# A change to a kernel

A Trainium2 kernel in Tile. Each change is traced through the code before it is run; then its result is given, and at the end why.

## The inputs

From the reference program:

~~~python
kernel_name = 'mk_conv_seq_d2_conv_nhwc64_677f05'
~~~

The reference program's inputs, by name, type and shape:

~~~text
x: float32 [4, 256, 256, 64]
L0_conv_g1: float32 [64]
L0_conv_b1: float32 [64]
L0_conv_g2: float32 [64]
L0_conv_b2: float32 [64]
L0_conv_w_te: float32 [64, 128]
L0_conv_b_te: float32 [128]
L0_conv_w_fc: float32 [256, 256]
L0_conv_b_fc: float32 [256]
L0_conv_w_tp: float32 [128, 64]
L0_conv_b_tp: float32 [64]
L0_conv_w_fe: float32 [64, 128]
L0_conv_b_fe: float32 [128]
L0_conv_w_dw: float32 [3, 3, 1, 128]
L0_conv_b_dw: float32 [128]
L0_conv_w_fp: float32 [128, 64]
L0_conv_b_fp: float32 [64]
L1_conv_w_real: float32 [64, 128, 128]
L1_conv_w_imag: float32 [64, 128, 128]
~~~

## The kernel

This version passes the check below. Parts that the changes do not touch are left out, as marked.

~~~python
from contextlib import ExitStack
from itertools import zip_longest
from types import SimpleNamespace
import numpy as np
import concourse.bass as bass
import concourse.tile as tile
from concourse import mybir
from concourse.masks import make_identity
from concourse._compat import with_exitstack
F32 = mybir.dt.float32
AF = mybir.ActivationFunctionType
ALU = mybir.AluOpType
AX = mybir.AxisListType
PSUM = bass.MemoryType.PSUM
DRAM = bass.MemoryType.DRAM
P = 128
N = 256
C = 64
HID = 128
KERNEL = 25
EPS = 1e-3
NPOS = float(N * N)
def _tables():
    n = np.arange(N)
    ang = 2.0 * np.pi * (np.outer(n, n) % N) / N
    cos, sin = np.cos(ang), np.sin(ang)
    fold = lambda m: m.reshape(2, P, -1).transpose(1, 0, 2).reshape(P, -1)
    kh = np.concatenate([np.arange(0, P, 2), np.arange(1, P, 2)])
    dh = np.concatenate([cos[:P, kh], -sin[:P, kh]], axis=1)
# ... lines 30 to 33 left out
    ihi[0] = 0.5 * cos[P, :P] / NPOS
    left = KERNEL - 1 - (KERNEL - 1) // 2
    avg = np.zeros((N, N))
    for t in range(N):
        for s in range(t - left, t - left + KERNEL):
            avg[t, min(max(s, 0), N - 1)] += 1.0 / KERNEL
    rest = np.eye(N) - avg
    fr, fi = cos[:P] @ rest, -sin[:P] @ rest
    icr, ici = 2.0 * cos[:P] / N, -2.0 * sin[:P] / N
    icr[0] *= 0.5
    taps = np.arange(9)
    dy, dx = taps // 3, taps % 3
    off_h = np.zeros((9, N))
    off_h[dy == 0, 0] = 1.0
    off_h[dy == 2, N - 1] = 1.0
    first = np.maximum(off_h, (dx == 0)[:, None])
    last = np.maximum(off_h, (dx == 2)[:, None])
    rows = off_h[:, [0, N - 1] * 4]
    edge = np.zeros((P, 2 * N + 8))
    edge[:9] = np.concatenate([first, last, rows], axis=1)
    by_parity = lambda m: np.concatenate([m[:P, 0::2], m[:P, 1::2]], axis=1)
    back = lambda m: np.concatenate([m[0::2, :P], m[1::2, :P]], axis=1)
    parts = {
        "dh": dh,
        "cw": by_parity(cos),
        "sw": by_parity(sin),
        "nsw": by_parity(-sin),
        "ci": back(cos),
        "si": back(sin),
        "nsi": back(-sin),
        "ihr": ihr,
        "ihi": ihi,
        "edge": edge,
        "f1": np.concatenate([fr, fi], axis=1),
        "f2": np.concatenate([-fi, fr], axis=1),
        "icr": icr,
        "ici": ici,
        "avgT": fold(avg.T),
    }
    cols, at = {}, 0
    for name, m in parts.items():
        cols[name] = (at, at + m.shape[1])
        at += m.shape[1]
    return np.concatenate(list(parts.values()), axis=1).astype(np.float32), cols
_TABLES, _COLS = _tables()
_L0_END = _COLS["ihi"][1]
_L1_START = _COLS["edge"][1]
@with_exitstack
def conv_seq_kernel(ctx: ExitStack, tc: tile.TileContext, a: dict, tables: bass.AP, out: bass.AP):
    nc = tc.nc
    x = a["x"]
    B = x.shape[0]
    consts = ctx.enter_context(tc.tile_pool(name="consts", bufs=1))
    psum = ctx.enter_context(tc.tile_pool(name="psum", bufs=8, space=PSUM))
    shared = ctx.enter_context(tc.tile_pool(name="shared", bufs=1))
    spill = ctx.enter_context(tc.tile_pool(name="spill", bufs=3, space=DRAM))
    spill1 = ctx.enter_context(tc.tile_pool(name="spill1", bufs=1, space=DRAM))
    def bank(name):
        return psum.tile([P, 512], F32, tag="bank", name=name)
    def column(ap):
        return ap.rearrange("(p o) -> p o", o=1)
    def row(ap):
        return ap.rearrange("(o n) -> o n", o=1)
    def const(shape, name):
        return consts.tile(shape, F32, tag=name, name=name)
    SW = 16
    x2_d = spill1.tile([B, N, N // SW, C, SW], F32, tag="x2_d", name="x2_d")
    tab = const([P, _L0_END], "tab")
    nc.sync.dma_start(tab, tables[:, :_L0_END])
    def table(name):
        return tab[:, _COLS[name][0] : _COLS[name][1]]
    halves = lambda name: table(name).rearrange("p (k n) -> p k n", k=2)
    dh, cw, sw, nsw = halves("dh"), halves("cw"), halves("sw"), halves("nsw")
    ci, si, nsi = halves("ci"), halves("si"), halves("nsi")
    ihr, ihi = table("ihr"), table("ihi")
    ident = const([P, P], "ident")
    make_identity(nc, ident)
# ... lines 111 to 126 left out
    with tc.tile_pool(name="prep", bufs=1) as prep:
        def load(shape, name, src):
            t = prep.tile(shape, F32, tag=name, name=name)
            nc.sync.dma_start(t, src)
            return t
# ... lines 132 to 141 left out
        centre = prep.tile([P, P], F32, tag="centre", name="centre")
# ... lines 143 to 146 left out
        w_teg = prep.tile([C, HID], F32, tag="w_teg", name="w_teg")
        nc.vector.tensor_scalar(w_teg, w_te, g1, None, ALU.mult)
        ps = bank("ps_teT")
        nc.tensor.matmul(ps[:, :C], w_teg, centre[:C, :C], start=True, stop=True)
        w_tegT = prep.tile([HID, C], F32, tag="w_tegT", name="w_tegT")
        nc.vector.tensor_copy(w_tegT, ps[:, :C])
        ps = bank("ps_wp")
# ... lines 154 to 158 left out
        ps = bank("ps_dc")
# ... lines 160 to 164 left out
        w_fe = prep.tile([P, HID], F32, tag="w_fe", name="w_fe")
        g2 = prep.tile([P, 1], F32, tag="g2", name="g2")
        for par in range(2):
# ... lines 168 to 178 left out
        w_feg = prep.tile([P, HID], F32, tag="w_feg", name="w_feg")
        nc.vector.tensor_scalar(w_feg, w_fe, g2, None, ALU.mult)
        ps = bank("ps_feg")
        nc.tensor.matmul(ps[:, :HID], centre, w_feg, start=True, stop=True)
        nc.vector.tensor_copy(w_feg, ps[:, :HID])
        w_dwh = prep.tile([P, 3, 4, HID], F32, tag="w_dwh", name="w_dwh")
# ... lines 185 to 187 left out
        w_mid = prep.tile([P, 3, HID], F32, tag="w_mid", name="w_mid")
        w_sum = prep.tile([P, 3, HID], F32, tag="w_sum", name="w_sum")
# ... lines 190 to 193 left out
        for dst, lo, dx in (
            (wc_main[0:C, 0], 0, 1),
            (wc_main[C:P, 0], C, 2),
            (wc_main[0:C, 1], 0, 0),
            (wc_main[C:P, 1], C, 1),
            (wc_half[0:C], 0, 2),
# ... lines 200 to 205 left out
        ps = bank("ps_b9")
# ... lines 207 to 209 left out
        b9 = prep.tile([9, HID], F32, tag="b9", name="b9")
        nc.vector.tensor_tensor(b9, b_fe9, ps[0:9, :HID], ALU.add)
        r_edge = prep.tile([9, HID], F32, tag="r_edge", name="r_edge")
        nc.vector.scalar_tensor_tensor(r_edge, b9, -1.0, w_dw, ALU.mult, ALU.mult)
        edge = load([9, 2 * N + 8], "edge", tables[0:9, _L0_END:_L1_START])
        ps = bank("ps_ec")
        nc.tensor.matmul(ps, r_edge, edge[:, 0 : 2 * N], start=True, stop=True)
        nc.vector.tensor_copy(edge_cols.rearrange("p e n -> p (e n)"), ps)
        ps = bank("ps_er")
        nc.tensor.matmul(ps[:, 0:8], r_edge, edge[:, 2 * N :], start=True, stop=True)
        nc.vector.tensor_copy(edge_rows.rearrange("p j e -> p (j e)"), ps[:, 0:8])
        ps = bank("ps_w9")
        nc.tensor.transpose(ps[:, 0:9], w_dw, ident[0:9, 0:9])
        sum9 = prep.tile([P, 1], F32, tag="sum9", name="sum9")
        nc.vector.tensor_reduce(sum9, ps[:, 0:9], AX.X, ALU.add)
        ps = bank("ps_bfe")
        nc.tensor.matmul(ps[:, 0:1], w_fe[0:C], b2, start=True, stop=True)
        bp = prep.tile([P, 1], F32, tag="bp", name="bp")
        nc.vector.tensor_scalar(bp, ps[:, 0:1], b_fe, sum9, ALU.add, ALU.mult)
        nc.vector.tensor_tensor(b_conv, bp, b_dw, ALU.add)
    def statistics(pool, src, name):
        n = src.shape[1]
        sq = shared.tile([P, n, C], F32, tag="sq", name=f"sq_{name}")
        total = pool.tile([P, n], F32, tag="total", name=f"total_{name}")
        var = pool.tile([P, n], F32, tag="var", name=f"var_{name}", bufs=3)
        squares = pool.tile([P, n], F32, tag="squares", name=f"squares_{name}")
        nc.scalar.activation(sq, src, AF.Square)
        nc.vector.tensor_reduce(total, src, AX.X, ALU.add)
        nc.vector.scalar_tensor_tensor(var, total, -1.0 / C, total, ALU.mult, ALU.mult)
        nc.vector.tensor_reduce(squares, sq, AX.X, ALU.add)
        nc.vector.scalar_tensor_tensor(var, var, C * EPS, squares, ALU.add, ALU.add)
        return var
    def scale(pool, src, dst, var, name):
        n = src.shape[1]
        rstd = pool.tile([P, n], F32, tag="rstd", name=f"rstd_{name}")
        nc.gpsimd.tensor_tensor(rstd, var, minus_half.to_broadcast([P, n]), ALU.pow)
        nc.gpsimd.tensor_tensor(dst, src, rstd.unsqueeze(2).to_broadcast([P, n, C]), ALU.mult)
    y_ds, u_ds = {}, {}
    def forward_h(pool):
        WH = 4
        NCH = P // WH
        flat = lambda t: t.rearrange("p t f w c -> p (t f w) c")
        chunks, var = {}, {}
        def load(j):
            b, q = divmod(j, NCH)
            xt = pool.tile([P, 2, 2, WH, C], F32, tag="xt", name=f"xt_{j}", bufs=3)
            for hf in range(2):
                w0 = hf * P + q * WH
                nc.sync.dma_start(
                    xt[:, :, hf],
                    x[b, :, w0 : w0 + WH, :].rearrange("(t p) w c -> p t w c", p=P),
                )
            chunks[j] = xt
        def measure(j):
            var[j] = statistics(pool, flat(chunks[j]), f"{j}")
        def norm(j):
            xt = flat(chunks[j])
            scale(pool, xt, xt, var.pop(j), f"{j}")
        def halves(j):
            xt = chunks[j]
            xb = pool.tile([P, 2, 2, WH, C], F32, tag="xb", name=f"xb_{j}", bufs=1)
            for i, op in enumerate((ALU.add, ALU.subtract)):
                nc.vector.tensor_tensor(xb[:, :, i], xt[:, :, 0], xt[:, :, 1], op)
            for i, op in enumerate((ALU.add, ALU.subtract)):
                nc.vector.tensor_tensor(xt[:, i], xb[:, 0], xb[:, 1], op)
        def transform(j):
            b, q = divmod(j, NCH)
            if q == 0:
                y_ds[b] = spill.tile([P, N, 2, C], F32, tag="y_d", name=f"y_d_{b}")
            xt = chunks.pop(j)
            yt = pool.tile([P, 2, WH, 2, C], F32, tag="yt", name=f"yt_{j}")
            for m in range(2):
                ps = bank(f"ps_y_{j}_{m}")
                for i in range(2):
                    nc.tensor.matmul(
                        ps[i * C : (i + 1) * C],
                        dh[:, m, i * C : (i + 1) * C],
                        xt[:, i].rearrange("p f w c -> p (f w c)"),
                        start=True,
                        stop=True,
                    )
                nc.scalar.copy(
                    yt[:, :, :, m, :], ps.rearrange("p (f w c) -> p f w c", f=2, c=C)
                )
            for par in range(2):
                w0 = par * P + q * WH
                nc.sync.dma_start(y_ds[b][:, w0 : w0 + WH], yt[:, par])
        return SimpleNamespace(
            load=load, measure=measure, norm=norm, halves=halves, transform=transform
        )
    def spectral(pool):
        KG, ZS = 4, 1
        NG = P // KG
        groups, per_group = {}, {}
        def load_group(j):
            b, g = divmod(j, NG)
            yb = pool.tile([P, 2, KG, 2 * C], F32, tag="yb", name=f"yb_{j}")
            for t in range(2):
                nc.sync.dma_start(
                    yb[:, t],
                    y_ds[b][g * KG : (g + 1) * KG, t * P : (t + 1) * P].rearrange(
                        "k p r c -> p k (r c)"
                    ),
                )
            groups[j] = yb
        def begin(j):
            yb = groups[j]
            blocks = [(yb, k) for k in range(KG)]
            if j % NG == 0:
                yr = pool.tile([P, 2, 2, 2 * C], F32, tag="yr", name=f"yr_{j}", bufs=1)
                nc.vector.memset(yr[:, :, :, C:], 0.0)
                nc.vector.tensor_copy(
                    yr[:, :, :, 0:C],
                    yb[:, :, 0, :].rearrange("p t (j c) -> p t j c", j=2),
                )
                blocks = [(yr, 0), (yr, 1)] + blocks[1:]
            zt = pool.tile([P, 2, 2, KG, C], F32, tag="zt", name=f"zt_{j}")
            groups[j] = zt
            per_group[j] = [blocks[i : i + 2] for i in range(0, len(blocks), 2)]
        prs = []
        for j in range(B * NG):
            slot = 0
            count = KG // 2 + (j % NG == 0)
            for i in range(count):
                prs.append({"g": j, "i": i, "n": f"{j}_{i}", "special": j % NG == 0 and i == 0})
                prs[-1]["last"] = i == count - 1
                prs[-1]["slot"] = slot
                slot += 1 if prs[-1]["special"] else 2
        def transform_full(pr):
            if pr["i"] == 0 and pr["g"] + 1 < B * NG:
                load_group(pr["g"] + 1)
            pr["blocks"] = per_group[pr["g"]][pr["i"]]
            ps = bank(f"ps_x_{pr['n']}")
            pr["todo"] = [
                (ps[:, j * N + t * P : j * N + (t + 1) * P], blk[:, t, k, :], t)
                for j, (blk, k) in enumerate(pr["blocks"])
                for t in range(2)
            ]
            pr["ps"] = ps
            for i, (dst, y, t) in enumerate(pr["todo"]):
                nc.tensor.matmul(dst, y, cw[:, t, :], start=i == 0, stop=False)
        def transform_half(pr):
            todo = pr.pop("todo")
            for i, (dst, y, t) in enumerate(todo):
                last = i == len(todo) - 1
                nc.tensor.matmul(dst[0:C], y[:, C:], sw[:, t, :], start=False, stop=last)
                nc.tensor.matmul(dst[C:], y[:, 0:C], nsw[:, t, :], start=False, stop=last)
            xs = pool.tile([P, 2, N], F32, tag="xs", name=f"xs_{pr['n']}")
            nf = len(pr["blocks"]) * N
            nc.scalar.copy(xs.rearrange("p j n -> p (j n)")[:, :nf], pr.pop("ps")[:, :nf])
            pr["xs"] = xs
            if pr["last"] and pr["g"] + 1 < B * NG:
                begin(pr["g"] + 1)
        def mix(pr):
            nf = len(pr["blocks"]) * N
            rhs = pr["xs"].rearrange("p j n -> p (j n)")[:, :nf]
            gts, res = [], []
            for half in range(2):
                cols = slice(half * HID, (half + 1) * HID)
                n = f"{pr['n']}_{half}"
                pss = [bank(f"ps_p_{n}_{r}") for r in range(2)]
                for r, ps in enumerate(pss):
                    rows = slice(r * C, (r + 1) * C)
                    nc.tensor.matmul(
                        ps[:, :nf],
                        wp[rows, cols],
                        rhs[rows],
                        start=True,
                        stop=r == 1 or not pr["special"],
                    )
                if pr["special"]:
                    nc.tensor.matmul(
                        pss[0][:, 0:1], w_fc[:, 0, cols], v_dc, start=False, stop=True
                    )
                gt = pool.tile([P, 2, 512], F32, tag=f"g{half}", name=f"g_{n}")
                nc.scalar.copy(gt[:, 1, :nf], pss[1][:, :nf])
                gts.append(gt)
                res.append(pss[0][:, :nf])
            pr["gts"], pr["nf"], pr["re"] = gts, nf, res
        def both(pr):
            nf = pr["nf"]
            for gt, re in zip(pr["gts"], pr.pop("re")):
                for i, op in enumerate((ALU.add, ALU.subtract)):
                    nc.vector.tensor_tensor(gt[:, i, :nf], re, gt[:, 1, :nf], op)
        def activate(pr):
            for half, gt in enumerate(pr["gts"]):
                g = gt[:, :, : pr["nf"]]
                nc.scalar.activation(g, g, AF.Gelu, bias=b_fc[:, half : half + 1])
        def fold(pr):
            for half, gt in enumerate(pr["gts"]):
                g = gt[:, :, : pr["nf"]]
                eng, op = ((nc.vector, ALU.add), (nc.gpsimd, ALU.subtract))[half]
                eng.tensor_tensor(g[:, 0], g[:, 0], g[:, 1], op)
            pr["d"] = [gt[:, 0] for gt in pr["gts"]]
        def project(pr):
            dr, di = pr["d"]
            ps = bank(f"ps_z_{pr['n']}")
            if pr["special"]:
                nf = N
                first = slice(0, N), slice(N, 2 * N)
                parts = (
                    ((w_tp, dr[:, first[0]]), (nw_tp, di[:, first[1]])),
                    ((w_tp, di[:, first[0]]), (w_tp, dr[:, first[1]])),
                )
                for r, terms in enumerate(parts):
                    for i, (w, d) in enumerate(terms):
                        nc.tensor.matmul(
                            ps[r * C : (r + 1) * C, :nf], w, d, start=i == 0, stop=i == 1 and r == 1
                        )
                    if r == 0:
                        nc.tensor.matmul(ps[0:C, 0:1], b_tp, at_dc, start=False, stop=True)
            else:
                nf = pr["nf"]
                for r, d in enumerate((dr, di)):
                    nc.tensor.matmul(
                        ps[r * C : (r + 1) * C, :nf], w_tp, d[:, :nf], start=True, stop=True
                    )
            zs = pool.tile([P, 512], F32, tag="zs", name=f"zs_{pr['n']}", bufs=ZS)
            nc.scalar.copy(zs[:, :nf], ps[:, :nf])
            pr["zs"] = zs[:, :nf]
        def turn(pr):
            zt, zs = groups[pr["g"]], pr["zs"]
            nf = zs.shape[1]
            ps = bank(f"ps_zt_{pr['n']}")
            for i in range(nf // P):
                nc.tensor.transpose(ps[:, i * P : (i + 1) * P], zs[:, i * P : (i + 1) * P], ident)
            nb = nf // N
            nc.scalar.copy(
                zt.rearrange("p t r k c -> p k (t r) c")[:, pr["slot"] : pr["slot"] + nb],
                ps[:, :nf].rearrange("p (j q c) -> p j q c", j=nb, c=C),
            )
        def back_w(pr):
            if not pr["last"]:
                return
            b, g = divmod(pr["g"], NG)
            if g == 0:
                u_ds[b] = spill.tile([P, N, 2, C], F32, tag="u_d", name=f"u_d_{b}")
            zt = groups.pop(pr["g"])
            ut = pool.tile([P, 2, KG, 2, C], F32, tag="ut", name=f"ut_{pr['g']}")
            pss = []
            for t in range(2):
                ps = bank(f"ps_u_{pr['g']}_{t}")
                for r, tbs in enumerate(((ci, nsi), (si, ci))):
                    for ri, tb in enumerate(tbs):
                        nc.tensor.matmul(
                            ps[:, r * KG * C : (r + 1) * KG * C],
                            tb[:, t, :],
                            zt[:, t, ri].rearrange("p k c -> p (k c)"),
                            start=ri == 0,
                            stop=ri == 1,
                        )
                pss.append(ps)
            even, odd = (ps.rearrange("p (r k c) -> p r k c", r=2, c=C) for ps in pss)
            u0, u1 = (ut[:, wt].rearrange("p k r c -> p r k c") for wt in range(2))
            nc.scalar.copy(u0, even)
            nc.vector.tensor_tensor(u1, u0, odd, ALU.subtract)
            nc.vector.tensor_tensor(u0, u0, odd, ALU.add)
            for wt in range(2):
                nc.sync.dma_start(
                    u_ds[b][g * KG : (g + 1) * KG, wt * P : (wt + 1) * P].rearrange(
                        "k p r c -> p k (r c)"
                    ),
                    ut[:, wt].rearrange("p k r c -> p k (r c)"),
                )
        def of(f):
            return lambda i: f(prs[i]) if 0 <= i < len(prs) else None
        return SimpleNamespace(
            load=load_group,
            begin=begin,
            xc=of(transform_full),
            xh=of(transform_half),
            mix=of(mix),
            both=of(both),
            activate=of(activate),
            fold=of(fold),
            project=of(project),
            turn=of(turn),
            back_w=of(back_w),
        )
    def convolution(pool):
        W = 8
        NCH = N // W
        TD, XN, FS = 4, 1, 2
        NP = W // 2
        x1s, ucs, var, xns, ts, ends, stores, gs, left = {}, {}, {}, {}, {}, {}, {}, {}, {}
        rows = lambda t: t.rearrange("p t w c -> p (t w) c")
        name = lambda j: f"c_{j[0]}_{j[1]}"
        def load_u(j):
            b, q = j
            ucs[j] = pool.tile([P, W, 2, C], F32, tag="uc", name=f"uc_{name(j)}")
            nc.sync.dma_start(ucs[j], u_ds[b][:, q * W : (q + 1) * W])
        def load_x(j):
            b, q = j
            x1s[j] = pool.tile([P, 2, W, C], F32, tag="x1", name=f"x1_{name(j)}", bufs=6)
            nc.sync.dma_start(
                x1s[j], x[b, :, q * W : (q + 1) * W, :].rearrange("(t p) w c -> p t w c", p=P)
            )
        def back_h(j):
            uc = ucs.pop(j)
            pss = [bank(f"ps_s_{name(j)}_{i}") for i in range(2)]
            for r, tb in enumerate((ihr, ihi)):
                for i in range(2):
                    nc.tensor.matmul(
                        pss[i],
                        tb[i * C : (i + 1) * C],
                        uc[i * C : (i + 1) * C, :, r, :],
                        start=r == 0,
                        stop=r == 1,
                    )
            left["s", j] = [ps.rearrange("p (w c) -> p w c", c=C) for ps in pss]
        def residual(j):
            x1, (se, so) = x1s[j], left.pop(("s", j))
            nc.vector.tensor_tensor(
                x1, x1, se.unsqueeze(1).to_broadcast([P, 2, W, C]), ALU.add
            )
            for t, op in enumerate((ALU.add, ALU.subtract)):
                nc.vector.tensor_tensor(x1[:, t], x1[:, t], so, op)
        def measure(j):
            var[j] = statistics(pool, rows(x1s[j]), name(j))
        def norm(j):
            xns[j] = pool.tile([P, 2, W, C], F32, tag="xn", name=f"xn_{name(j)}", bufs=XN)
            scale(pool, rows(x1s[j]), rows(xns[j]), var.pop(j), name(j))
        tt = pool.tile([P, NP, N + 2], F32, tag="tt", name="tt", bufs=1)
        nc.vector.memset(tt[:, :, 0 : N + 2 : N + 1], 0.0)
        def to_channels(jj):
            xn = xns.pop(jj)
            for j in range(0, NP, 2):
                ps = bank(f"ps_t_{name(jj)}_{j}")
                for i in range(2):
                    for t in range(2):
                        nc.tensor.transpose(
                            ps[:, i * N + t * P : i * N + (t + 1) * P],
                            xn[:, t, 2 * (j + i) : 2 * (j + i) + 2, :].rearrange(
                                "p w c -> p (w c)"
                            ),
                            ident,
                        )
                nc.scalar.copy(
                    tt[:, j : j + 2, 1 : N + 1], ps.rearrange("p (j h) -> p j h", j=2)
                )
        def row_sums(j):
            td = pool.tile([P, 4, NP, P], F32, tag="td", name=f"td_{name(j)}", bufs=TD)
            by_row = lambda lo: tt[:, :, lo : lo + N].rearrange("p j (i r) -> p r j i", r=2)
            for r, k in ((0, 0), (1, 3)):
                nc.vector.tensor_tensor(
                    td[:, k], by_row(0)[:, r], by_row(2)[:, r], ALU.subtract
                )
            even, odd = by_row(1)[:, 0], by_row(1)[:, 1]
            nc.vector.tensor_tensor(td[:, 1], odd, even, ALU.add)
            nc.vector.tensor_tensor(td[:, 2], odd, even, ALU.subtract)
            ts[j] = td
        def beside(j, par):
            b, q = j
            got = ((0, q - 1, NP - 1, 1), (1, q, 0, NP - 1)) if par == 0 else (
                (0, q, 1, NP - 1), (NP - 1, q + 1, 0, 1)
            )
            return [(s, ts[b, k], at, n) for s, k, at, n in got if 0 <= k < NCH]
# ... lines 567 to 595 left out
        def conv_first(j):
            gs[j] = [
                pool.tile([P, NP, N], F32, tag=f"h{par}", name=f"h_{name(j)}_{par}")
                for par in range(2)
            ]
            odd = [g[:, :, 1:N:2] for g in gs[j]]
            m1s, left["m", j] = products(j, (1, 2))
            for par, m1 in enumerate(m1s):
                nc.scalar.copy(odd[par], m1)
        def combine_first(j):
            even, odd = ([g[:, :, r:N:2] for g in gs[j]] for r in range(2))
            for par, m2 in enumerate(left.pop(("m", j))):
                nc.vector.tensor_tensor(even[par], odd[par], m2, ALU.add)
                nc.vector.tensor_tensor(odd[par], odd[par], m2, ALU.subtract)
        def conv_rest(j):
            left["r", j] = products(j, (0, 3))
        def combine_rest(j):
            for r, ms in enumerate(left.pop(("r", j))):
                for par, m in enumerate(ms):
                    g = gs[j][par][:, :, r:N:2]
                    nc.vector.tensor_tensor(g, g, m, (ALU.add, ALU.subtract)[r])
            for par, g in enumerate(gs[j]):
                lo, hi = 0, NP
                if j[1] == 0 and par == 0:
                    nc.vector.tensor_tensor(g[:, 0], g[:, 0], edge_cols[:, 0], ALU.add)
                    lo = 1
                if j[1] == NCH - 1 and par == 1:
                    hi = NP - 1
                    nc.vector.tensor_tensor(g[:, hi], g[:, hi], edge_cols[:, 1], ALU.add)
                both = g[:, lo:hi, 0 : N : N - 1]
                nc.vector.tensor_tensor(both, both, edge_rows[:, lo:hi], ALU.add)
        def activate(j):
            for g in gs[j]:
                flat = g.rearrange("p j h -> p (j h)")
                nc.scalar.activation(flat, flat, AF.Gelu, bias=b_conv)
        def finish(j, i0):
            ps = bank(f"ps_f_{name(j)}_{i0}")
            for par in range(2):
                nc.tensor.matmul(
                    ps[par * C : (par + 1) * C],
                    w_fp,
                    gs[j][par][:, i0 : i0 + 2, :].rearrange("p j h -> p (j h)"),
                    start=True,
                    stop=True,
                )
            fs = pool.tile([P, 2, 2, P], F32, tag="fs", name=f"fs_{name(j)}_{i0}", bufs=FS)
            nc.scalar.copy(fs.rearrange("p i t h -> p (i t h)"), ps)
            ends[j, i0] = fs
        def turn(j):
            left["f", j] = []
            for i0 in range(0, NP, 2):
                fs = ends.pop((j, i0))
                ps = bank(f"ps_ft_{name(j)}_{i0}")
                pv = ps.rearrange("p (t w c) -> p t w c", t=2, c=C)
                for t in range(2):
                    for i in range(2):
                        nc.tensor.transpose(
                            pv[:, t, 2 * i : 2 * i + 2, :].rearrange("p w c -> p (w c)"),
                            fs[:, i, t],
                            ident,
                        )
                left["f", j].append((i0, pv))
        def store(j):
            b, q = j
            x1 = x1s.pop(j)
            for i0, pv in left.pop(("f", j)):
                s, w0 = divmod(q * W + 2 * i0, SW)
                if s not in stores:
                    stores[s] = pool.tile([P, 2, C, SW], F32, tag="st", name=f"st_{b}_{s}")
                for t in range(2):
                    nc.vector.tensor_tensor(
                        stores[s][:, t, :, w0 : w0 + 4].rearrange("p c w -> p w c"),
                        x1[:, t, 2 * i0 : 2 * i0 + 4, :],
                        pv[:, t],
                        ALU.add,
                    )
                if w0 + 4 == SW:
                    st = stores.pop(s)
                    for t in range(2):
                        nc.sync.dma_start(x2_d[b, t * P : (t + 1) * P, s], st[:, t])
            del gs[j]
        def of(f):
            return lambda j, *args: f(j, *args) if j is not None else None
        return SimpleNamespace(
            load_u=of(load_u),
            load_x=of(load_x),
            back_h=of(back_h),
            residual=of(residual),
            measure=of(measure),
            norm=of(norm),
            to_channels=of(to_channels),
            row_sums=of(row_sums),
            first=of(conv_first),
            combine_first=of(combine_first),
            rest=of(conv_rest),
            combine_rest=of(combine_rest),
            activate=of(activate),
            finish=of(finish),
            turn=of(turn),
            store=of(store),
        )
    m_d = spill1.tile([C, P, 2, N], F32, tag="m_d", name="m_d")
    def matrices(pool):
        t1 = pool.tile([P, tables.shape[1] - _L1_START], F32, tag="t1", name="t1", bufs=1)
        nc.sync.dma_start(t1, tables[:, _L1_START:])
        def table1(name):
            return t1[:, _COLS[name][0] - _L1_START : _COLS[name][1] - _L1_START]
        f1, f2, icr, ici = (table1(k) for k in ("f1", "f2", "icr", "ici"))
        avgT = table1("avgT")
        CG = 4
        w = {}
        def load(c):
            for k, name in enumerate(("w_real", "w_imag")):
                w[k] = pool.tile([P, CG, P], F32, tag=f"w{k}", name=f"w{k}_{c}", bufs=3)
                nc.sync.dma_start(w[k], a[name][c : c + CG].rearrange("c m k -> m c k"))
        def first(c):
            ps = bank(f"ps_v_{c}")
            nc.tensor.matmul(ps, w[0][:, c % CG, :], f1, start=True, stop=False)
            nc.tensor.matmul(ps, w[1][:, c % CG, :], f2, start=False, stop=True)
            vs = pool.tile([P, 2, N], F32, tag="vs", name=f"vs_{c}", bufs=4)
            nc.scalar.copy(vs.rearrange("p r n -> p (r n)"), ps)
            return c, vs
        def second(c, vs):
# ... lines 719 to 728 left out
            mt = pool.tile([P, 2, N], F32, tag="mt", name=f"mt_{c}", bufs=3)
# ... lines 730 to 740 left out
    CG = 8
    CM, CO = 2, 2
    BH = max(1, B // 2)
    b_fp = const([P, C], "b_fp")
    nc.sync.dma_start(b_fp, row(a["b_fp"]).to_broadcast([P, C]))
    def x2_load(pool, c, b0, bufs):
        xc = pool.tile([P, 2, BH, N // SW, CG, SW], F32, tag="xc", name=f"xc_{c}_{b0}", bufs=bufs)
        for b in range(BH):
            for t in range(2):
                nc.sync.dma_start(
                    xc[:, t, b], x2_d[b0 + b, t * P : (t + 1) * P, :, c : c + CG, :]
                )
        return xc
    def matrix_load(pool, c):
        mt = pool.tile([P, CM, 2, N], F32, tag="mt", name=f"mt_{c}", bufs=6)
        nc.sync.dma_start(mt, m_d[c : c + CM].rearrange("c p t n -> p c t n"))
        return mt
    def layer1(c, b0, mts, xc, pool):
        nf = BH * N
        oc = None
        for i in range(CG):
            if i % CO == 0:
                oc = pool.tile([P, 2, BH, CO, N], F32, tag="oc", name=f"oc_{c + i}_{b0}", bufs=2)
            for to in range(2):
                ps = bank(f"ps_o_{c + i}_{to}_{b0}")
                for t in range(2):
# ... lines 767 to 772 left out
                    )
                dst = oc[:, to, :, i % CO, :]
                src = ps[:, :nf].rearrange("p (b n) -> p b n", n=N)
                bias = b_fp[:, c + i : c + i + 1]
                if to:
                    nc.scalar.activation(dst, src, AF.Identity, bias=bias)
                else:
                    nc.vector.tensor_scalar(dst, src, bias, None, ALU.add)
            if i % CO == CO - 1:
                at = c + i + 1 - CO
                for to in range(2):
                    for b in range(BH):
                        nc.sync.dma_start(
                            out[b0 + b, to * P : (to + 1) * P, at : at + CO, :], oc[:, to, b]
                        )
    ET = mybir.EngineType
    in_order = tc.manual_schedule(engines={ET.PE, ET.DVE, ET.Activation, ET.Pool})
    FWD, KH, COLS = P // 4, P // 2 + 1, N // 8
    S0 = FWD + 3
    def opened(b):
        return divmod(KH * (b + 1) + 3, 2)
    chunk_at, at = {}, 0
    for b in range(B):
        at = max(at, S0 + opened(b)[0] + 1)
        for q in range(COLS):
            chunk_at[at] = (b, q)
            at += 1
    END = at + 4
    def starting(n, f, m):
        if n >= 2:
            f.transform(n - 2)
        f.load(n + 1)
        f.measure(n)
        next(m, None)
        f.norm(n)
        if n >= 1:
            f.halves(n - 1)
        next(m, None)
    class Absent:
        def __getattr__(self, name):
            return lambda *args: None
    absent = Absent()
    def period(n, f, s, c):
        i = 2 * (n - S0)
        j = [chunk_at.get(n - k) for k in range(5)]
        ahead = chunk_at.get(n + 1)
        f0, f1, f2, fn = (f if n - k < B * FWD else absent for k in (0, 1, 2, -1))
        c.back_h(j[0])
        c.combine_first(j[3])
        s.both(i - 2)
        c.residual(j[0])
        s.mix(i - 1)
        s.activate(i - 2)
        c.finish(j[4], 0)
        c.finish(j[4], 2)
        if ahead and ahead[1]:
            c.load_u(ahead)
        s.both(i - 1)
        s.fold(i - 2)
        c.measure(j[0])
        s.activate(i - 1)
        s.xc(i)
        s.back_w(i - 4)
        s.turn(i - 3)
        c.to_channels(j[1])
        c.norm(j[0])
        c.row_sums(j[1])
        c.rest(j[3])
        f0.measure(n)
        s.xh(i)
        f2.transform(n - 2)
        fn.load(n + 1)
        s.project(i - 2)
        c.combine_rest(j[3])
        s.fold(i - 1)
        f0.norm(n)
        c.turn(j[4])
        c.store(j[4])
        if ahead and ahead[1]:
            c.load_x(ahead)
        f1.halves(n - 1)
        c.activate(j[3])
        s.xc(i + 1)
        s.back_w(i - 3)
        s.turn(i - 2)
        c.first(j[2])
        s.mix(i)
        s.xh(i + 1)
        s.project(i - 1)
        if ahead and not ahead[1]:
            c.load_u(ahead)
            c.load_x(ahead)
    with in_order, ExitStack() as right:
        with (
            tc.tile_pool(name="fwd", bufs=2, side="left") as fwd,
            tc.tile_pool(name="mix", bufs=2, side="left") as mixing,
        ):
            f, s = forward_h(fwd), spectral(mixing)
            f.load(0)
            with tc.tile_pool(name="matrices", bufs=2, side="right") as pool:
                m = matrices(pool)
                for n in range(S0):
                    starting(n, f, m)
                s.load(0)
                s.begin(0)
            conv = right.enter_context(tc.tile_pool(name="conv", bufs=2, side="right"))
# ... lines 879 to 881 left out
        with tc.tile_pool(name="seq", bufs=1, side="left", reuse_waits="tile") as seq:
# ... lines 883 to 887 left out
            with tc.tile_pool(name="seq2", bufs=1, side="right", reuse_waits="tile") as seq2:
# ... lines 889 to 895 left out
_INS = {
# ... lines 897 to 907 left out
def kernel(**inputs):
# ... lines 909 to 913 left out
    for name, short in _INS.items():
        v = np.ascontiguousarray(inputs[name])
        arrays[f"in_{name}_dram"] = v
        aps[short] = nc.dram_tensor(
# ... lines 918 to 920 left out
    tables = nc.dram_tensor("in_tables_dram", _TABLES.shape, F32, kind="ExternalInput").ap()
    b = inputs["x"].shape[0]
    out = nc.dram_tensor("out_0_dram", (b, N, C, N), F32, kind="ExternalOutput").ap()
# ... lines 924 to 928 left out
~~~

## The check

Each version is built for the chip and then run in the instruction-level simulator with its race detector on. The run must end, and the outputs must be finite and agree with the reference within bounds. A version can fail by a data race, a semaphore race, a deadlock, NaN or inf, wrong values, a read of memory that it has not written, or a refusal by the build. The simulator fills memory that was never written with NaN and refuses most reads of bytes that still belong to an earlier tile. Tile gives a tile its slot at its first write; tiles of one tag take their slots in the order in which the code first writes them, while other ready work may be reordered; a deadlock over slots is found when the kernel is built.

## Change 1, to the kernel above

~~~diff
--- before.py
+++ after.py
@@ -51,13 +51,23 @@
     rows = off_h[:, [0, N - 1] * 4]
     edge = np.zeros((P, 2 * N + 8))
     edge[:9] = np.concatenate([first, last, rows], axis=1)
-    by_parity = lambda m: np.concatenate([m[:P, 0::2], m[:P, 1::2]], axis=1)
+    quarter = np.arange(P // 2)
+    xre = np.zeros((P, 2, P))
+    plain = np.ones((P, 2))
+    for par in range(2):
+        xre[: P // 2, par] = cos[quarter, par::2]
+        xre[P // 2 :, par] = sin[quarter, par::2]
+        xre[P // 2, par] = (cos, sin)[par][P // 2, par::2]
+        plain[P // 2 + 1 - par :, par] = 0.0
+    xim = xre * np.where(plain == 1.0, 1.0, -1.0)[:, :, None]
+    xre, xim = xre.reshape(P, -1), xim.reshape(P, -1)
     back = lambda m: np.concatenate([m[0::2, :P], m[1::2, :P]], axis=1)
     parts = {
         "dh": dh,
-        "cw": by_parity(cos),
-        "sw": by_parity(sin),
-        "nsw": by_parity(-sin),
+        "xre": xre,
+        "xim": xim,
+        "plain": plain,
+        "turned": 1.0 - plain,
         "ci": back(cos),
         "si": back(sin),
         "nsi": back(-sin),
@@ -103,7 +113,8 @@
     def table(name):
         return tab[:, _COLS[name][0] : _COLS[name][1]]
     halves = lambda name: table(name).rearrange("p (k n) -> p k n", k=2)
-    dh, cw, sw, nsw = halves("dh"), halves("cw"), halves("sw"), halves("nsw")
+    dh, xre, xim = halves("dh"), halves("xre"), halves("xim")
+    plain, turned = table("plain"), table("turned")
     ci, si, nsi = halves("ci"), halves("si"), halves("nsi")
     ihr, ihi = table("ihr"), table("ihi")
     ident = const([P, P], "ident")
@@ -239,63 +250,104 @@
         nc.vector.tensor_reduce(squares, sq, AX.X, ALU.add)
         nc.vector.scalar_tensor_tensor(var, var, C * EPS, squares, ALU.add, ALU.add)
         return var
-    def scale(pool, src, dst, var, name):
-        n = src.shape[1]
+    def root(pool, var, name):
+        n = var.shape[1]
         rstd = pool.tile([P, n], F32, tag="rstd", name=f"rstd_{name}")
         nc.gpsimd.tensor_tensor(rstd, var, minus_half.to_broadcast([P, n]), ALU.pow)
+        return rstd
+    def scale(src, dst, rstd):
+        n = src.shape[1]
         nc.gpsimd.tensor_tensor(dst, src, rstd.unsqueeze(2).to_broadcast([P, n, C]), ALU.mult)
     y_ds, u_ds = {}, {}
     def forward_h(pool):
-        WH = 4
-        NCH = P // WH
+        WH = 2
+        NCH = P // 2 // WH
         flat = lambda t: t.rearrange("p t f w c -> p (t f w) c")
-        chunks, var = {}, {}
+        chunks, var, rstd, sums = {}, {}, {}, {}
         def load(j):
             b, q = divmod(j, NCH)
-            xt = pool.tile([P, 2, 2, WH, C], F32, tag="xt", name=f"xt_{j}", bufs=3)
-            for hf in range(2):
-                w0 = hf * P + q * WH
-                nc.sync.dma_start(
-                    xt[:, :, hf],
-                    x[b, :, w0 : w0 + WH, :].rearrange("(t p) w c -> p t w c", p=P),
-                )
+            w0 = q * WH
+            xt = pool.tile([P, 2, 4, WH, C], F32, tag="xt", name=f"xt_{j}", bufs=3)
+            cols = lambda at, n: x[b, :, at : at + n, :].rearrange("(t p) w c -> p t w c", p=P)
+            for f in range(2):
+                nc.sync.dma_start(xt[:, :, 2 * f], cols(f * P + w0, WH))
+                if q == 0:
+                    nc.sync.dma_start(xt[:, :, 2 * f + 1, 0:1], cols(f * P + P - 1, 1))
+                    nc.sync.dma_start(xt[:, :, 2 * f + 1, 1:2], cols(f * P + P // 2, 1))
+                else:
+                    nc.sync.dma_start(xt[:, :, 2 * f + 1], cols(f * P + P - w0 - 1, WH))
             chunks[j] = xt
         def measure(j):
             var[j] = statistics(pool, flat(chunks[j]), f"{j}")
         def norm(j):
+            rstd[j] = root(pool, var.pop(j), f"{j}")
+        def scaled(j):
             xt = flat(chunks[j])
-            scale(pool, xt, xt, var.pop(j), f"{j}")
+            scale(xt, xt, rstd.pop(j))
         def halves(j):
-            xt = chunks[j]
-            xb = pool.tile([P, 2, 2, WH, C], F32, tag="xb", name=f"xb_{j}", bufs=1)
+            xt = chunks.pop(j)
+            xb = pool.tile([P, 2, 2, 2, WH, C], F32, tag="xb", name=f"xb_{j}", bufs=1)
+            for par, op in enumerate((ALU.add, ALU.subtract)):
+                nc.vector.tensor_tensor(
+                    xb[:, :, par].rearrange("p t f w c -> p t (f w c)"),
+                    xt[:, :, 0:2].rearrange("p t f w c -> p t (f w c)"),
+                    xt[:, :, 2:4].rearrange("p t f w c -> p t (f w c)"),
+                    op,
+                )
+            one, two = xb[:, :, :, 0], xb[:, :, :, 1, ::-1]
+            new = [xt[:, :, 0:4:3], xt[:, :, 1:3]]
+            if j % NCH == 0:
+                nc.vector.tensor_copy(xt[:, :, 0:4:2, 0], one[:, :, :, 0])
+                nc.vector.tensor_copy(xt[:, :, 1:4:2, 0], two[:, :, :, 0])
+                one, two = one[:, :, :, 1], two[:, :, :, 1]
+                new = [v[:, :, :, 1] for v in new]
+            for dst, op in zip(new, (ALU.add, ALU.subtract)):
+                nc.vector.tensor_tensor(dst, one, two, op)
+            sums[j] = xb.rearrange("p t r f w c -> p t (r f w c)")
             for i, op in enumerate((ALU.add, ALU.subtract)):
-                nc.vector.tensor_tensor(xb[:, :, i], xt[:, :, 0], xt[:, :, 1], op)
-            for i, op in enumerate((ALU.add, ALU.subtract)):
-                nc.vector.tensor_tensor(xt[:, i], xb[:, 0], xb[:, 1], op)
+                x0, x1 = (xt[:, t].rearrange("p f w c -> p (f w c)") for t in range(2))
+                nc.vector.tensor_tensor(sums[j][:, i], x0, x1, op)
         def transform(j):
             b, q = divmod(j, NCH)
             if q == 0:
                 y_ds[b] = spill.tile([P, N, 2, C], F32, tag="y_d", name=f"y_d_{b}")
-            xt = chunks.pop(j)
-            yt = pool.tile([P, 2, WH, 2, C], F32, tag="yt", name=f"yt_{j}")
+            xb = sums.pop(j)
+            yt = pool.tile([P, 2, 2, WH, 2, C], F32, tag="yt", name=f"yt_{j}")
+            pss = []
             for m in range(2):
                 ps = bank(f"ps_y_{j}_{m}")
                 for i in range(2):
                     nc.tensor.matmul(
                         ps[i * C : (i + 1) * C],
                         dh[:, m, i * C : (i + 1) * C],
-                        xt[:, i].rearrange("p f w c -> p (f w c)"),
+                        xb[:, i],
                         start=True,
                         stop=True,
                     )
+                pss.append(ps.rearrange("p (r f w c) -> p r f w c", r=2, f=2, c=C))
+            for m in range(2):
+                dst = yt[:, :, :, :, m, :]
+                ap = list(dst.ap)
+                ap[1] = (ap[1][0] + (1 - 2 * m) * C, ap[1][1])
                 nc.scalar.copy(
-                    yt[:, :, :, m, :], ps.rearrange("p (f w c) -> p f w c", f=2, c=C)
-                )
+                    bass.AP(dst.tensor, dst.offset, ap), pss[m].rearrange("p r f w c -> p f r w c")
+                )
+            if q == 0:
+                for m in range(2):
+                    nc.scalar.copy(yt[:, 1, 0, 0, m, :], pss[m][:, 0, 1, 0])
             for par in range(2):
-                w0 = par * P + q * WH
-                nc.sync.dma_start(y_ds[b][:, w0 : w0 + WH], yt[:, par])
+                rows = y_ds[b][:, par * P : (par + 1) * P].rearrange("k (f r) m c -> k f r m c", f=2)
+                nc.sync.dma_start(
+                    rows[:, :, q * WH : (q + 1) * WH].rearrange("k f r m c -> k f (r m c)"),
+                    yt[:, :, par].rearrange("p f w m c -> p f (w m c)"),
+                )
         return SimpleNamespace(
-            load=load, measure=measure, norm=norm, halves=halves, transform=transform
+            load=load,
+            measure=measure,
+            norm=norm,
+            scaled=scaled,
+            halves=halves,
+            transform=transform,
         )
     def spectral(pool):
         KG, ZS = 4, 1
@@ -317,11 +369,15 @@
             blocks = [(yb, k) for k in range(KG)]
             if j % NG == 0:
                 yr = pool.tile([P, 2, 2, 2 * C], F32, tag="yr", name=f"yr_{j}", bufs=1)
-                nc.vector.memset(yr[:, :, :, C:], 0.0)
-                nc.vector.tensor_copy(
-                    yr[:, :, :, 0:C],
-                    yb[:, :, 0, :].rearrange("p t (j c) -> p t j c", j=2),
-                )
+                for r in range(2):
+                    for part, mask in enumerate((plain, turned)):
+                        at = ((r + part) % 2) * C
+                        nc.vector.tensor_tensor(
+                            yr[:, :, r, part * C : (part + 1) * C],
+                            yb[:, :, 0, at : at + C],
+                            mask.unsqueeze(2).to_broadcast([P, 2, C]),
+                            ALU.mult,
+                        )
                 blocks = [(yr, 0), (yr, 1)] + blocks[1:]
             zt = pool.tile([P, 2, 2, KG, C], F32, tag="zt", name=f"zt_{j}")
             groups[j] = zt
@@ -335,33 +391,29 @@
                 prs[-1]["last"] = i == count - 1
                 prs[-1]["slot"] = slot
                 slot += 1 if prs[-1]["special"] else 2
-        def transform_full(pr):
+        def transform_w(pr):
             if pr["i"] == 0 and pr["g"] + 1 < B * NG:
                 load_group(pr["g"] + 1)
-            pr["blocks"] = per_group[pr["g"]][pr["i"]]
+            blocks = per_group[pr["g"]][pr["i"]]
             ps = bank(f"ps_x_{pr['n']}")
-            pr["todo"] = [
-                (ps[:, j * N + t * P : j * N + (t + 1) * P], blk[:, t, k, :], t)
-                for j, (blk, k) in enumerate(pr["blocks"])
-                for t in range(2)
-            ]
-            pr["ps"] = ps
-            for i, (dst, y, t) in enumerate(pr["todo"]):
-                nc.tensor.matmul(dst, y, cw[:, t, :], start=i == 0, stop=False)
-        def transform_half(pr):
-            todo = pr.pop("todo")
-            for i, (dst, y, t) in enumerate(todo):
-                last = i == len(todo) - 1
-                nc.tensor.matmul(dst[0:C], y[:, C:], sw[:, t, :], start=False, stop=last)
-                nc.tensor.matmul(dst[C:], y[:, 0:C], nsw[:, t, :], start=False, stop=last)
+            for j, (blk, k) in enumerate(blocks):
+                for t in range(2):
+                    for r, tb in enumerate((xre, xim)):
+                        nc.tensor.matmul(
+                            ps[r * C : (r + 1) * C, j * N + t * P : j * N + (t + 1) * P],
+                            blk[:, t, k, r * C : (r + 1) * C],
+                            tb[:, t, :],
+                            start=True,
+                            stop=True,
+                        )
             xs = pool.tile([P, 2, N], F32, tag="xs", name=f"xs_{pr['n']}")
-            nf = len(pr["blocks"]) * N
-            nc.scalar.copy(xs.rearrange("p j n -> p (j n)")[:, :nf], pr.pop("ps")[:, :nf])
+            nf = pr["nf"] = len(blocks) * N
+            nc.scalar.copy(xs.rearrange("p j n -> p (j n)")[:, :nf], ps[:, :nf])
             pr["xs"] = xs
             if pr["last"] and pr["g"] + 1 < B * NG:
                 begin(pr["g"] + 1)
         def mix(pr):
-            nf = len(pr["blocks"]) * N
+            nf = pr["nf"]
             rhs = pr["xs"].rearrange("p j n -> p (j n)")[:, :nf]
             gts, res = [], []
             for half in range(2):
@@ -385,7 +437,7 @@
                 nc.scalar.copy(gt[:, 1, :nf], pss[1][:, :nf])
                 gts.append(gt)
                 res.append(pss[0][:, :nf])
-            pr["gts"], pr["nf"], pr["re"] = gts, nf, res
+            pr["gts"], pr["re"] = gts, res
         def both(pr):
             nf = pr["nf"]
             for gt, re in zip(pr["gts"], pr.pop("re")):
@@ -398,8 +450,8 @@
         def fold(pr):
             for half, gt in enumerate(pr["gts"]):
                 g = gt[:, :, : pr["nf"]]
-                eng, op = ((nc.vector, ALU.add), (nc.gpsimd, ALU.subtract))[half]
-                eng.tensor_tensor(g[:, 0], g[:, 0], g[:, 1], op)
+                op = (ALU.add, ALU.subtract)[half]
+                nc.gpsimd.tensor_tensor(g[:, 0], g[:, 0], g[:, 1], op)
             pr["d"] = [gt[:, 0] for gt in pr["gts"]]
         def project(pr):
             dr, di = pr["d"]
@@ -476,8 +528,8 @@
         return SimpleNamespace(
             load=load_group,
             begin=begin,
-            xc=of(transform_full),
-            xh=of(transform_half),
+            x=of(transform_w),
+            done=of(lambda pr: pr["last"]),
             mix=of(mix),
             both=of(both),
             activate=of(activate),
@@ -491,7 +543,7 @@
         NCH = N // W
         TD, XN, FS = 4, 1, 2
         NP = W // 2
-        x1s, ucs, var, xns, ts, ends, stores, gs, left = {}, {}, {}, {}, {}, {}, {}, {}, {}
+        x1s, ucs, var, xns, ts, ends, stores, gs, left, rstd = ({} for _ in range(10))
         rows = lambda t: t.rearrange("p t w c -> p (t w) c")
         name = lambda j: f"c_{j[0]}_{j[1]}"
         def load_u(j):
@@ -527,8 +579,10 @@
         def measure(j):
             var[j] = statistics(pool, rows(x1s[j]), name(j))
         def norm(j):
+            rstd[j] = root(pool, var.pop(j), name(j))
+        def scaled(j):
             xns[j] = pool.tile([P, 2, W, C], F32, tag="xn", name=f"xn_{name(j)}", bufs=XN)
-            scale(pool, rows(x1s[j]), rows(xns[j]), var.pop(j), name(j))
+            scale(rows(x1s[j]), rows(xns[j]), rstd.pop(j))
         tt = pool.tile([P, NP, N + 2], F32, tag="tt", name="tt", bufs=1)
         nc.vector.memset(tt[:, :, 0 : N + 2 : N + 1], 0.0)
         def to_channels(jj):
@@ -683,6 +737,7 @@
             residual=of(residual),
             measure=of(measure),
             norm=of(norm),
+            scaled=of(scaled),
             to_channels=of(to_channels),
             row_sums=of(row_sums),
             first=of(conv_first),
@@ -790,7 +845,7 @@
     FWD, KH, COLS = P // 4, P // 2 + 1, N // 8
     S0 = FWD + 3
     def opened(b):
-        return divmod(KH * (b + 1) + 3, 2)
+        return divmod(KH * (b + 1) + 2, 2)
     chunk_at, at = {}, 0
     for b in range(B):
         at = max(at, S0 + opened(b)[0] + 1)
@@ -803,8 +858,9 @@
             f.transform(n - 2)
         f.load(n + 1)
         f.measure(n)
+        f.norm(n)
         next(m, None)
-        f.norm(n)
+        f.scaled(n)
         if n >= 1:
             f.halves(n - 1)
         next(m, None)
@@ -817,48 +873,54 @@
         j = [chunk_at.get(n - k) for k in range(5)]
         ahead = chunk_at.get(n + 1)
         f0, f1, f2, fn = (f if n - k < B * FWD else absent for k in (0, 1, 2, -1))
+        early = s.done(i - 3)
         c.back_h(j[0])
         c.combine_first(j[3])
-        s.both(i - 2)
+        s.both(i - 1)
         c.residual(j[0])
-        s.mix(i - 1)
-        s.activate(i - 2)
+        s.activate(i - 1)
+        s.fold(i - 1)
+        s.project(i - 2)
         c.finish(j[4], 0)
         c.finish(j[4], 2)
+        s.x(i)
         if ahead and ahead[1]:
             c.load_u(ahead)
-        s.both(i - 1)
-        s.fold(i - 2)
         c.measure(j[0])
-        s.activate(i - 1)
-        s.xc(i)
-        s.back_w(i - 4)
-        s.turn(i - 3)
+        c.norm(j[0])
         c.to_channels(j[1])
-        c.norm(j[0])
         c.row_sums(j[1])
+        s.turn(i - 2)
+        s.back_w(i - 3)
+        c.scaled(j[0])
         c.rest(j[3])
-        f0.measure(n)
-        s.xh(i)
+        if early:
+            f0.measure(n)
+            f0.norm(n)
+            f0.scaled(n)
+        s.mix(i)
+        c.combine_rest(j[3])
+        s.both(i)
+        s.project(i - 1)
+        s.x(i + 1)
         f2.transform(n - 2)
         fn.load(n + 1)
-        s.project(i - 2)
-        c.combine_rest(j[3])
-        s.fold(i - 1)
-        f0.norm(n)
+        c.activate(j[3])
+        f1.halves(n - 1)
         c.turn(j[4])
         c.store(j[4])
         if ahead and ahead[1]:
             c.load_x(ahead)
-        f1.halves(n - 1)
-        c.activate(j[3])
-        s.xc(i + 1)
-        s.back_w(i - 3)
-        s.turn(i - 2)
+        s.turn(i - 1)
+        s.back_w(i - 2)
+        s.activate(i)
+        s.fold(i)
+        if not early:
+            f0.measure(n)
+            f0.norm(n)
+            f0.scaled(n)
         c.first(j[2])
-        s.mix(i)
-        s.xh(i + 1)
-        s.project(i - 1)
+        s.mix(i + 1)
         if ahead and not ahead[1]:
             c.load_u(ahead)
             c.load_x(ahead)
~~~

### Trace

1. The hunks, in order.
 - `_tables`: `cw/sw/nsw` become `xre/xim` [128, 256] and `plain/turned` [128, 2]. The views of `tab` follow.
 - `scale` splits into `root` (tag `rstd`) and `scale`.
 - `forward_h`: WH = 2, `xt` [P,2,4,2,C], `xb` [P,2,2,2,2,C], mirrored loads, a fold in `halves`, and `yt` [P,2,2,2,2,C] written through a hand-built AP. The stores into `y_d` change too.
 - `begin`: `yr` is made by four masked products.
 - `transform_w` replaces the two transform stages, with one `ps_x` bank.
 - `fold` moves wholly to Pool. `scaled` and `done` are added.
 - `opened` uses +2, and `starting` and `period` are reordered.

2. Loads. q=0 loads columns 0,1 in f=0, columns 127 and 64 in f=1, and the same plus 128 in f=2,3. All eight (f,w) cells are filled for both t. At q=5, w0=10 and the mirror starts at 117, giving 117,118; reversed, these are 118,117, the partners of 10,11. At q=31, w0=62 and the mirrors are 65,66 and 193,194, in bounds. NCH = 32 equals FWD, and n in `statistics` is 2·4·2 = 16, as before.

3. Is the fold algebra right? `xb` par 0 is x[n]+x[n+128] and par 1 is the difference, for the plain and mirrored columns. For even k the cosine needs the sum with the mirror; for odd k the cosine changes sign at 128−n, so it needs the difference. `new` puts adds in slots 0 and 3 and subtracts in 1 and 2. That makes slot 0 even-cos, 1 even-sin, 2 odd-cos, 3 odd-sin. At q=0, w=0, column 0 goes to slots 0,2 and column 64 to 1,3. Table row 64 is cos for even k and sin for odd, exactly `(cos, sin)[par][P // 2, par::2]`. The fold agrees with the tables.

4. Does `halves` overwrite something it still needs? `xt` is read into `xb` before `xt` is rewritten; `xb` is read by all fold ops before `sums[j][:, i]` rewrites it. All are DVE instructions, with the dependencies tracked per tile. `sums[:, i]` is 2·2·2·64 = 512 columns, one bank wide. `xb` has bufs=1, and `transform(n-2)` reads it before `halves(n-1)` takes the slot in both drivers.

5. Operand shapes. Strides in `xb` are c 1, w 64, f 128, par 256, t 512. `one` folds to (t par) 4 step 256 by 128. `two` folds to 4 step 256, 2 step −64, 64. The destination `0:4:3` is t step 512, step 384, then 128. Each fits three free dimensions, which the Trainium skill's page on DVE scalar operands gives for the two-tensor layout. The written views have four free dims, so this rests on the builder merging them per operand; that is unknown and remains a small doubt, together with the negative slice. Both inputs start at partition 0, so no quadrant mismatch arises.

6. The hand-built AP. `yt` strides are m 64, w 128, dim2 256, dim1 512. For m=0 the offset is 0 and dim1 step 576, so f=1 lands in m-slot 1. For m=1 the offset is 64 and step 448, so f=1 lands at 512, m-slot 0. Together the two copies cover each of the 1024 elements once. The largest index for m=0 is 576+256+128+63 = 1023, inside the row. The step is within the partition, so the SBUF rule on dim 0 is kept. The destination merges to 2, 4 step 128, 64, and the source to 2, 2, 128. The q=0 fix writes `yt[:, 1, 0, 0, m, :]` afterwards on the same ACT queue to the same tile, from `pss[m][:, 0, 1, 0]`: even, column 64, unswapped, as row 64 of `plain` column 0 says.

7. `y_d` rows. For par, `(f r)` splits 128 as 2·64; q writes r = 2q,2q+1 for both f. q=0..31 covers all 64. Row order matches `xre`: cos rows 0–63, sin rows 64–127.

8. `transform_w`. The real part is cos·Yre + sin·Yim; the sin rows hold Yim in slot 0. The imaginary part is cos·Yim − sin·Yre; the sin rows hold Yre in slot 1 and `xim` is negated there. Each matmul is [128,64]ᵀ by [128,128], with start and stop both true. Does a later start destroy earlier columns? The Trainium skill's PSUM page says that it clears bits over the bank and quadrants, not data, and no group here accumulates further. This closes.

9. `begin`. For k=0 the two slots carry two real rows, as the old memset and copy used them. `plain` rows take slot r into the real half and zero the imaginary half; `turned` rows take slot (r+1)%2 into the imaginary half. All 256 columns of both `yr` blocks are written.
 - Masks [P,2] broadcast to [P,2,C], matching the input.

10. Pipeline by hand. Even pair i: `x`, `mix`, `both`, `activate`, `fold` in period n; `project(i-2)` and `turn(i-2)` in n+1, and `back_w(i-2)` at its end. Odd pair: `x` and `mix` in n; `both` to `turn` in n+1; `back_w(i-3)` in n+2. `zs` with ZS=1 alternates project, turn, project, turn. At `mix(i)` only the `g` tiles of i−1 and i are live, two slots; `mix(i+1)` follows `project(i-1)`. `zt` holds at most two groups when `turn(i-2)` precedes `back_w(i-3)`.

11. Is there a PSUM slot deadlock? At period start, first's two and mix's two banks are held; `back_h` makes six. `combine_first`, `both` and `residual` drain them. `rest` should hold four (the body of `products` is left out; two lists of two are consumed), and `mix(i)` adds four for eight, with the pss[1] banks freed by its own ACT copies. `combine_rest` and `both(i)` then drain in the same order on DVE. At the end, `first` four plus `mix` four is again at most eight. No holder waits on a later instruction.

12. `opened`. KH = 65. Pair 64 is even: its `back_w` is at the end of S0+33; the chunk is at S0+34 and `load_u` comes after it in S0+33. Pair 129 is odd: its `back_w` has i=132, period S0+66; the chunk is at S0+67 and `load_u` ends S0+66. Both follow the writes.
 - Reads of `y_d`: batch 1 group 0 loads at pair 63, n = 35+31 = 66, and `transform(63)` ran at 65. Batch 2 would load at pair 128, n = 99, after 97.

13. Forward slots. `load(n+1)` reuses the `xt` of n−2, whose last reader is now `halves(n-2)`, one period earlier. `norm` precedes `scaled` on Pool in both the early and late branches. In the convolution, `scaled(j[0])` writes the single `xn` after `to_channels(j[1])` read it. The GPSIMD fold uses SBUF only. `xt`, `xb` and `yt` keep 1024 elements each, and `tab` shrinks, so no space sum is needed.

14. Weighing. The algebra, slots, banks and DRAM order all close. The riskiest access is the `yt` write with the altered step, closed by the 576/448 count that tiles the buffer exactly. The remaining risk is a build refusal over four-dimensional views or the reversed slice. A pass is the forecast.

Verdict before the run: it passes the check (chance of passing: 84 in 100).

### Result

The version passed the check. It also gave the right result on a Trainium2 chip.

## Why change 1 passed

A near version produced NaN or inf:

~~~text
NonfiniteError: u_d_1_7242 has 4096 nan elements, 3.125%
~~~

From that version to this one:

~~~diff
--- before.py
+++ after.py
@@ -846,5 +846,5 @@
     S0 = FWD + 3
     def opened(b):
-        return divmod(KH * (b + 1) + 1, 2)
+        return divmod(KH * (b + 1) + 2, 2)
     chunk_at, at = {}, 0
     for b in range(B):
~~~

The easiest place to break was the handover from `back_w` to `load_u` through `u_ds`. Tile orders a load only behind writes already traced, so this rests on program order (from the code).

Pair 129 is the last of batch 1. `s.back_w(i - 3)` reaches it at i = 132, in period S0+66. With `return divmod(KH * (b + 1) + 2, 2)`, opened(1) gives quotient 66, from 132/2. `at = max(at, S0 + opened(b)[0] + 1)` then puts chunk (1, 0) at S0+67. Its `c.load_u(ahead)` is issued at the end of S0+66, after that `back_w`.

With `+ 1` the quotient is 65, from 131/2. The chunk falls at S0+66, and its load is issued at the end of S0+65, before the last group is written.

The message fits exactly. One load reads 128·8·2·64 = 131072 elements. The missing group of KG = 4 rows holds 4·8·2·64 = 4096 of them, which is 3.125%, and the tensor named is `u_d_1`.

Batch 0 does not expose the fault: 66 and 67 both halve to 33, and pair 64 is written in S0+33, before the load that ends that period. The near version on a chip: not run.

The trace in hindsight. The forecast was right. Step 12 decided it. It places pair 129's `back_w` at i = 132, period S0+66, and the load at the end of the same period, and both recount correctly. Step 14 ranks the `yt` write as riskiest, but the near version shows that the handover had the thinner margin: one count less in `opened` breaks it.



The result settles the doubt of steps 5 and 14: the build accepts the views with four free dimensions and the reversed slice, and the chip's values are right. Step 11 rested partly on the left-out body of `products`, where it assumed four banks for `rest`. The pass shows that no deadlock arises, but does not print that count.

To carry over. When a change shifts pipeline stages around a DRAM spill, compute for every batch the period of the last group's write and of the first load that reads it. A halved odd count can hide the error in batch 0 and show it in batch 1.
